# A change to a kernel

A Trainium2 kernel in raw Bass. Each change is traced through the code before it is run; then its result is given, and at the end why.

## The inputs

From the reference program:

~~~python
kernel_name = 'mk_lm_tower_d4_tok_ids512_r4_db50ca'
~~~

The reference program's inputs, by name, type and shape:

~~~text
x: int32 [16, 128]
L0_tok_token_emb_table: float32 [512, 120]
L0_tok_type_emb_table: float32 [5, 8]
L0_tok_ln_gamma: float32 [128]
L0_tok_ln_beta: float32 [128]
L0_attn_ln1_g: float32 [128]
L0_attn_ln1_b: float32 [128]
L0_attn_Wq: float32 [128, 128]
L0_attn_bq: float32 [128]
L0_attn_Wk: float32 [128, 128]
L0_attn_bk: float32 [128]
L0_attn_Wv: float32 [128, 128]
L0_attn_bv: float32 [128]
L0_attn_Wo: float32 [128, 128]
L0_attn_bo: float32 [128]
L0_attn_ln2_g: float32 [128]
L0_attn_ln2_b: float32 [128]
L0_attn_W1: float32 [128, 512]
L0_attn_b1: float32 [512]
L0_attn_W2: float32 [512, 128]
L0_attn_b2: float32 [128]
L0_ffn_Wr: float32 [128, 8]
L0_ffn_br: float32 [8]
L0_ffn_W1: float32 [8, 128, 512]
L0_ffn_b1: float32 [8, 512]
L0_ffn_W2: float32 [8, 512, 128]
L0_ffn_b2: float32 [8, 128]
L1_attn_Wq: float32 [256, 128]
L1_attn_Wk: float32 [256, 128]
L1_attn_Wv: float32 [256, 128]
L1_attn_Ww: float32 [256, 128]
L1_attn_Wbeta: float32 [8, 128]
L1_attn_bbeta: float32 [8]
L1_attn_Wg: float32 [8, 128]
L1_attn_bg: float32 [8]
L1_attn_Wo: float32 [128, 256]
L1_ffn_Wg: float32 [128, 32]
L1_ffn_W1: float32 [32, 128, 128]
L1_ffn_b1: float32 [32, 128]
L1_ffn_W2: float32 [32, 128, 128]
L1_ffn_b2: float32 [32, 128]
L2_attn_wq: float32 [128, 1024]
L2_attn_bq: float32 [1024]
L2_attn_wk: float32 [128, 1024]
L2_attn_bk: float32 [1024]
L2_attn_wv: float32 [128, 1024]
L2_attn_bv: float32 [1024]
L2_attn_score_w: float32 [256, 1]
L2_attn_score_b: float32 [1]
L2_attn_fc_w: float32 [1024, 128]
L2_attn_fc_b: float32 [128]
L2_attn_ln_g: float32 [128]
L2_attn_ln_b: float32 [128]
L2_ffn_Wr: float32 [128, 8]
L2_ffn_br: float32 [8]
L2_ffn_W1: float32 [8, 128, 128]
L2_ffn_b1: float32 [8, 128]
L2_ffn_W2: float32 [8, 128, 128]
L2_ffn_b2: float32 [8, 128]
L3_attn_Wqk: float32 [128, 256]
L3_attn_bqk: float32 [256]
L3_attn_lepe_w: float32 [128, 1, 3]
L3_attn_lepe_b: float32 [128]
L3_ffn_router_w: float32 [64, 128]
L3_ffn_bias_corr: float32 [64]
L3_ffn_Wg: float32 [64, 128, 160]
L3_ffn_Wu: float32 [64, 128, 160]
L3_ffn_Wd: float32 [64, 160, 128]
L3_ffn_sWg: float32 [128, 128]
L3_ffn_sWu: float32 [128, 128]
L3_ffn_sWd: float32 [128, 128]
~~~

## The kernel

This version passes the check below. Parts that the changes do not touch are left out, as marked.

~~~python
import math
from contextlib import ExitStack
import concourse.bass as bass
from concourse import mybir
f32 = mybir.dt.float32
f16 = mybir.dt.float16
i32 = mybir.dt.int32
u32 = mybir.dt.uint32
ALU = mybir.AluOpType
ACT = mybir.ActivationFunctionType
AX = mybir.AxisListType
T = 128
B = 16
D = 128
EPS = 1e-5
class Own:
    def __init__(self, engine, sem, first=0):
        self.engine, self.sem, self.at = engine, sem, first
# ... lines 19 to 26 left out
    def sb(self, name, shape, dt=f32):
        return self.ctx.enter_context(self.nc.sbuf_tensor(name, shape, dt))
    def ps(self, name, shape, dt=f32):
        return self.ctx.enter_context(self.nc.psum_tensor(name, shape, dt))
    def sem(self, name):
        handle = self.nc.alloc_semaphore(name=name)
        Space.used.append(handle)
        return handle
# ... lines 35 to 103 left out
def constants_and_embedding(nc, W, K):
    with Space(nc) as s:
# ... lines 106 to 111 left out
        part = s.sb("part", [T, B, 8])
# ... lines 113 to 161 left out
        self.ident = s.sb("ident", [T, T])
        self.ones = s.sb("ones", [T, T])
        self.up_to = s.sb("up_to", [T, T])
        self.before = s.sb("before", [T, T])
        self.after = s.sb("after", [T, T])
# ... lines 167 to 173 left out
def causal_linear_attention_block(nc, W, K, xin, x2):
    HEADS, DH = 8, 16
    HALF = HEADS // 2
    with Space(nc) as s:
# ... lines 178 to 215 left out
        p_t, p_qk, p_v, p_n, p_at, p_o = (s.ps("a0_p_" + n, [T, 512]) for n in ("t", "qk", "v", "n", "at", "o"))
        num = p_n[:, 0:HEADS * (DH + 1)].rearrange("t (h e) -> t h e", h=HEADS)
        hs_ready, t_ps, h1t_ready, qk_ps, v_ps, xb_ready, neg_ready, ex_ready, qk_ready, v_ready, n_ps, at_ready, \
            att_ps, att_ready, o_ps, x2_ready, ones_ready, own = (s.sem("a0_" + n) for n in (
# ... lines 220 to 227 left out
        with nc.Block() as block:
# ... lines 229 to 255 left out
            def _(v):
# ... lines 257 to 275 left out
                def finish(b):
                    v.wait_ge(o_ps, b + 1)
# ... lines 278 to 301 left out
            def _(act):
                def transposed(n):
                    act.wait_ge(t_ps, n + 1)
                    nc.scalar.activation(h1t[:], p_t[:, 0:T], ACT.Copy).then_inc(h1t_ready, 1)
# ... lines 306 to 313 left out
                def finish(b):
                    act.wait_ge(att_ps, b + 1)
                    nc.scalar.activation(att[:], p_at[:, 0:T], ACT.Copy).then_inc(att_ready, 1)
# ... lines 317 to 327 left out
            def _(pe):
                def transpose_in(n, p):
                    pe.wait_ge(hs_ready, n + 1)
                    nc.tensor.transpose(p_t[:, 0:T], hs[:, p], K.ident[:]).then_inc(t_ps, 1)
# ... lines 332 to 346 left out
                def transpose_out(b):
                    pe.wait_ge(at_ready, b + 1)
                    nc.tensor.transpose(p_at[:, 0:T], at_[:], K.ident[:]).then_inc(att_ps, 1)
                def project_out(b):
                    pe.wait_ge(att_ready, b + 1)
                    pe.wait_ge(x2_ready, b + 1)
                    nc.tensor.matmul(p_o[:, 0:D], att[:], wo[:], start=True, stop=True).then_inc(o_ps, 1)
# ... lines 354 to 382 left out
def dense_ffn_block(nc, W, K, x2):
    CH = 4
    with Space(nc) as s:
# ... lines 386 to 407 left out
        hid = s.sb("f_hid", [T, CH, 2, T])
        p_x = s.ps("f_p_x", [T, 4, T])
        p_y = [s.ps(f"f_p_y{p}", [T, 4, T]) for p in range(2)]
        p_h = s.ps("f_p_h", [T, CH, 2, T])
        hs_ready, t_ps, h2t_ready, h_ps, hid_ready, y_ps, y_done, base_ready = (s.sem("f_" + n) for n in (
            "hs_ready", "t_ps", "h2t_ready", "h_ps", "hid_ready", "y_ps", "y_done", "base_ready"))
        with nc.Block() as block:
            @block.gpsimd
            def _(g):
                def tokens(n, p):
                    g.wait_ge(t_ps, n + 1)
                    g.tensor_copy(hs[:, p], h2[:, bass.ds(2 * n, 2), :]).then_inc(hs_ready, 1)
# ... lines 420 to 437 left out
            def _(act):
                def transposed(n, p):
                    act.wait_ge(t_ps, n + 3)
                    nc.scalar.activation(h2t[:, p], p_x[:, 0:2], ACT.Copy).then_inc(h2t_ready, 1)
                def body(b, p, first, last):
                    for c in range(CH):
                        act.wait_ge(h_ps, 2 * b + c // 2 + 1)
                        nc.scalar.activation(hid[:, c], p_h[:, c], ACT.Relu, bias=b1[:, c:c + 1]).then_inc(hid_ready, 1)
# ... lines 446 to 479 left out
SLOTS = 128
# ... lines 481 to 483 left out
        self.experts, self.picks, self.tiles = experts, picks, tiles
# ... lines 485 to 487 left out
        self.expert_of = s.sb(name + "_expert_of", [1, tiles], i32)
def router_logits_block(nc, name, K, xn, xn_dram, w_dram, experts, logits, bias_dram=None):
    Q = 4
    with Space(nc) as s:
# ... lines 492 to 494 left out
        p_t = [s.ps(f"{name}_p_t{k}", [D, Q, T]) for k in range(B // Q)]
        p_l = [s.ps(f"{name}_p_l{k}", [T, 512]) for k in range(B // Q)]
        stored, loads, t_ps, xt_ready, l_ps = (s.sem(name + "_" + n) for n in (
            "stored", "loads", "t_ps", "xt_ready", "l_ps"))
        n_loads = 32 if bias_dram is not None else 16
        with nc.Block() as block:
# ... lines 501 to 527 left out
            def _(act):
                for k in range(B // Q):
                    act.wait_ge(t_ps, k + 1)
                    nc.scalar.activation(xt[:, Q * k:Q * k + Q, :], p_t[k][:], ACT.Copy).then_inc(xt_ready, 1)
# ... lines 532 to 542 left out
def sort_block(nc, name, K, route, index, chosen=None, capacity=None):
    E, P, NT = route.experts, route.picks, route.tiles
    COLS = B * E
    NB = max(1, COLS // 512)
    with Space(nc) as s:
# ... lines 548 to 587 left out
            who_ps, own, filled = (s.sem(name + "_" + n) for n in (
                "consts", "mask_ready", "rank_ps", "cnt_ps", "col_ps", "col_ready", "cum_ps", "passed_ready",
                "te_ps", "cur_ready", "hots", "hots_used", "who_ps", "own", "filled"))
        with nc.Block() as block:
# ... lines 592 to 606 left out
            def _(v):
# ... lines 608 to 687 left out
                def turn(i, p):
                    v.wait_ge(hots_used, i + 1)
                    nc.vector.tensor_copy(cur[:, p], columns[:, :, bass.ds(i * R, R)]).then_inc(cur_ready, 1)
# ... lines 691 to 731 left out
class ExpertWeights:
    def __init__(self, s, name, experts, chunks, w1, b1_t, w2, b2):
        E, CH = experts, chunks
# ... lines 735 to 754 left out
def expert_tiles_block(nc, name, K, route, xn_dram, o_dram, weights):
    E, NT, CH = route.experts, route.tiles, weights.chunks
    w1a, w2a, b1a, b2a = weights.w1, weights.w2, weights.b1, weights.b2
    U = 4
    TURNS = NT // U
    assert NT % (2 * U) == 0
    with Space(nc) as s:
        who2 = s.sb(name + "_who2", [SLOTS, 2, U], i32)
        xg = s.sb(name + "_xg", [SLOTS, 2, U, D])
# ... lines 764 to 767 left out
        hid = s.sb(name + "_hid", [T, U, CH, SLOTS])
        ob = s.sb(name + "_ob", [SLOTS, U, D])
        p_t = [s.ps(f"{name}_p_t{u}", [T, 4, SLOTS]) for u in range(U)]
        p_h = [s.ps(f"{name}_p_h{u}", [T, 4, SLOTS]) for u in range(U)]
        stored = [s.sem(f"{name}_stored{half}") for half in range(U // 2)]
        who_ready, w_ready, t_ps, xgt_ready, h_ps, hid_ready, o_ps, ob_ready = (
# ... lines 774 to 776 left out
        with nc.Block() as block:
            @block.gpsimd
            def _(g):
                for u in range(U):
                    g.sem_inc(t_ps[u], 2)
                def turn(i, p):
                    for u in range(U):
                        g.wait_ge(t_ps[u], i + 1)
                        g.tensor_copy(who2[:, p, u:u + 1], route.who[:, bass.ds(U * i + u, 1)]).then_inc(who_ready[u], 1)
                        g.wait_ge(who_ready[u], i + 1)
                        g.nop(nofuse=True)
                        g.indirect_dma_start(out=xg[:, p, u, :], out_offset=None, in_=xn_dram,
                                             in_offset=bass.IndirectOffsetOnAxis(ap=who2[:, p, u:u + 1], axis=0)
# ... lines 790 to 792 left out
            def _(sp):
                for u in range(U):
                    sp.sem_inc(ob_ready[u], 1)
                def turn(i, p):
                    for half in range(U // 2):
                        pair = slice(2 * half, 2 * half + 2)
                        for u in (2 * half, 2 * half + 1):
                            sp.wait_ge(ob_ready[u], i + 2)
                        sp.dma_start(o_dram[bass.ds((U * i + 2 * half) * SLOTS, 2 * SLOTS), :].rearrange(
                            "(u p) c -> p u c", p=SLOTS), ob[:, pair, :]).then_inc(stored[half], 16)
# ... lines 803 to 806 left out
            def _(pe):
                pe.wait_ge(weights.loads, weights.count)
                def turn(i, p):
                    for u in range(U):
                        pe.wait_ge(gathered[p][u], 8 * (i - p) + 16)
                        pe.wait_ge(ob_ready[u], i + 1)
                        nc.tensor.transpose(p_t[u][:, 0], xg[:, p, u, :], K.ident[:]).then_inc(t_ps[u], 1)
                    for u in range(U):
                        pe.wait_ge(w_ready[u], i + 1)
                        pe.wait_ge(xgt_ready[u], i + 1)
                        for c in range(CH):
                            last = nc.tensor.matmul(p_h[u][:, c], w1b[:, p, u, c * T:(c + 1) * T], xgt[:, u, :],
                                                    start=True, stop=True)
                        last.then_inc(h_ps[u], 1)
                    for u in range(U):
                        e = pe.value_load(route.expert_of[0:1, bass.ds(U * i + u, 1)], min_val=0, max_val=E - 1)
                        for c in range(CH):
                            pe.wait_ge(hid_ready[u], CH * i + c + 1)
                            last = nc.tensor.matmul(p_t[u][:, 3], hid[:, u, c],
                                                    w2a[:, bass.ds(e, 1), c * D:(c + 1) * D].rearrange(
                                                        "p e n -> p (e n)"), start=c == 0, stop=c == CH - 1)
                        last.then_inc(o_ps[u], 1)
                turns(pe, TURNS, turn)
            @block.scalar
            def _(act):
                def turn(i, p):
                    for u in range(U):
                        act.wait_ge(t_ps[u], i + 3)
                        nc.scalar.activation(xgt[:, u, :], p_t[u][:, 0], ACT.Copy).then_inc(xgt_ready[u], 1)
                    for u in range(U):
                        act.wait_ge(h_ps[u], i + 1)
                        for c in range(CH):
                            nc.scalar.activation(hid[:, u, c], p_h[u][:, c], ACT.Relu,
# ... lines 840 to 842 left out
            def _(v):
# ... lines 844 to 846 left out
                def fetch(n, p, early):
                    for u in range(U):
                        if not early:
                            v.wait_ge(ob_ready[u], n)
                        e = v.value_load(route.expert_of[0:1, bass.ds(U * n + u, 1)], min_val=0, max_val=E - 1)
                        nc.vector.tensor_copy(b1b[:, p, u, :], b1a[:, bass.ds(e, 1), :].rearrange("p e k -> p (e k)"))
                        nc.vector.tensor_copy(b2b[:, p, u, :], b2a[:, bass.ds(e, 1), :].rearrange("p e n -> p (e n)"))
                        nc.vector.tensor_copy(w1b[:, p, u, :], w1a[:, bass.ds(e, 1), :].rearrange("p e n -> p (e n)")
                                              ).then_inc(w_ready[u], 1)
                def body(b, p, first, last):
                    if not last:
                        fetch(b + 1, 1 - p, first)
                    for u in range(U):
                        v.wait_ge(o_ps[u], b + 1)
                        v.wait_ge(stored[u // 2], 16 * b + 16)
                        nc.vector.tensor_tensor(ob[:, u, :], p_t[u][:, 3], b2b[:, p, u, :], ALU.add).then_inc(ob_ready[u], 1)
                sequences(v, body, lambda: fetch(0, 0, True), count=TURNS)
def combine_block(nc, name, K, route, o_dram, n_seq, beside=None):
    P = route.picks
    R = n_seq * P
    TURNS = B // (2 * n_seq)
    with Space(nc) as s:
# ... lines 869 to 872 left out
        got = [[s.sem(f"{name}_got{u}_{r}") for r in range(R)] for u in range(2)]
# ... lines 874 to 876 left out
        with nc.Block() as block:
            @block.gpsimd
            def _(g):
                for u in range(2):
                    g.sem_inc(used[u], 1)
                with g.Fori(0, TURNS) as i:
                    for u in range(2):
                        g.wait_ge(used[u], i + 1)
                        g.tensor_copy(at[:, u, :], dest_c[:, bass.ds((2 * i + u) * R, R)]).then_inc(at_ready[u], 1)
                        g.wait_ge(at_ready[u], i + 1)
                        g.nop(nofuse=True)
                        for r in range(R):
                            g.indirect_dma_start(out=og[:, u, r, :], out_offset=None, in_=o_dram,
                                                 in_offset=bass.IndirectOffsetOnAxis(ap=at[:, u, r:r + 1], axis=0)
# ... lines 891 to 896 left out
            def _(v):
                if beside is not None:
                    beside.start(v)
                with v.Fori(0, TURNS) as i:
                    for u in range(2):
                        if beside is not None:
                            beside.step(v, i, u)
                        for r in range(R):
# ... lines 905 to 910 left out
                            ins = nc.vector.scalar_tensor_tensor(out=K.h[:, b, :], in0=og[:, u, r, :],
                                                                 scalar=gate_c[:, bass.ds(n, 1)], in1=K.h[:, b, :],
# ... lines 913 to 918 left out
def top1_experts(nc, W, K, name, experts, chunks, soft_gate):
    NT = 8 * -(-(NTOK // SLOTS + experts - 1) // 8)
    xn_dram = nc.dram_tensor(name + "_xn_dram", (NTOK, D), f32, kind="Internal").ap()
    o_dram = nc.dram_tensor(name + "_o_dram", (NT * SLOTS, D), f32, kind="Internal").ap()
    with Space(nc) as s:
        route = Route(s, name, experts, 1, NT)
        weights = ExpertWeights(s, name, experts, chunks, W[name + "_W1"], W[name + "_b1_t"], W[name + "_W2"],
                                W[name + "_b2"])
        with Space(nc) as s2:
            xn = s2.sb(name + "_xn", [T, B, D])
            logits = s2.sb(name + "_logits", [T, B, experts])
            layer_norm_block(nc, name + "_ln", K.h, xn)
            router_logits_block(nc, name + "_r", K, xn, xn_dram, W[name + "_Wr"], experts, logits, W[name + "_br"])
# ... lines 932 to 934 left out
            low = s2.sb(name + "_low", [T, B, experts])
# ... lines 936 to 939 left out
            with nc.Block() as block:
# ... lines 941 to 946 left out
                def _(v):
                    chain = Own(v, own)
                    if soft_gate:
                        chain.done(nc.vector.tensor_reduce(out=total[:], in_=logits[:], axis=AX.X, op=ALU.max))
                        nc.vector.tensor_tensor(low[:], logits[:], per_row(total[:], experts),
# ... lines 952 to 971 left out
def householder_attention(nc, W, K):
# ... lines 973 to 981 left out
    with Space(nc) as s:
# ... lines 983 to 998 left out
        with Space(nc) as s2:
# ... lines 1000 to 1006 left out
            with nc.Block() as block:
# ... lines 1008 to 1036 left out
                def _(act):
                    def transposed(n, p):
                        act.wait_ge(t_ps, n + 3)
                        nc.scalar.activation(xts[:, p], p_t[p][:, 0:T], ACT.Copy)
                        nc.scalar.activation(xt[:, n, :], p_t[p][:, 0:T], ACT.Copy).then_inc(xts_ready, 1)
                    def body(b, p, first, last):
# ... lines 1043 to 1045 left out
                        nc.scalar.activation(kv[:, b], p_kv[p][:], ACT.Copy).then_inc(kv_done, 1)
                    sequences(act, body, lambda: transposed(0, 0))
                @block.tensor
                def _(pe):
                    def transpose_in(n, p):
                        pe.wait_ge(xs_ready, n + 1)
                        nc.tensor.transpose(p_t[p][:, 0:T], xs[:, p], K.ident[:]).then_inc(t_ps, 1)
# ... lines 1053 to 1067 left out
        with Space(nc) as s2:
            sq = s2.sb("a1_sq", [T, B, F])
            with nc.Block() as block:
                @block.gpsimd
                def _(g):
                    half = slice(B // 2, B)
                    g.tensor_tensor(out=sq[:, half], in0=wn[:, half], in1=wn[:, half], op=ALU.mult).then_inc(squared, 1)
                @block.vector
                def _(v):
                    half = slice(0, B // 2)
# ... lines 1078 to 1106 left out
def diagonal_products(nc, s, K, wn, bg, wt, diag_dram):
    NH, DH, PER, CK = 8, 32, 4, 32
    NC = T // CK
    with Space(nc) as s:
# ... lines 1111 to 1113 left out
        p_t = [s.ps(f"a1d_p_t{u}", [T, 4, T]) for u in range(2)]
        p_d = s.ps("a1d_p_d", [T, PER, 512])
        pd = p_d[:, :, 0:2 * CK].rearrange("t j (g i) -> t j g i", g=2)
        ws_ready, bws_ready, t_ps, wts_ready, d_ps, neg_ready, kept, stored = (s.sem("a1d_" + n) for n in (
            "ws_ready", "bws_ready", "t_ps", "wts_ready", "d_ps", "neg_ready", "kept", "stored"))
        with nc.Block() as block:
# ... lines 1120 to 1148 left out
            def _(act):
                with act.Fori(0, B // 2) as i:
                    for p in range(2):
# ... lines 1152 to 1154 left out
                        nc.scalar.activation(wts[:, p], p_t[p][:], ACT.Copy).then_inc(wts_ready, 1)
                        nc.scalar.activation(wt[:, b], p_t[p][:], ACT.Copy).then_inc(kept, 1)
            @block.tensor
            def _(pe):
                def transposes(n, p):
# ... lines 1160 to 1162 left out
                    for k in range(4):
                        last = nc.tensor.transpose(p_t[p][:, k], ws[:, p, k // 2, (k % 2) * T:(k % 2 + 1) * T], K.ident[:])
                    last.then_inc(t_ps, 1)
                def body(b, p, first, last):
# ... lines 1167 to 1171 left out
                    for c in range(NC):
                        t = slice(CK * c, CK * c + CK)
                        for g in range(2):
                            for j in range(PER):
                                r = slice(DH * j, DH * j + DH)
# ... lines 1177 to 1183 left out
            def _(sp):
                with sp.Fori(0, B // 2) as i:
                    sp.wait_ge(neg_ready, 2 * i + 4)
                    sp.dma_start(diag_dram[bass.ds(i * 2 * NH, 2 * NH)].rearrange("p t c -> t p c"),
                                 neg[:, bass.ds(2 * i, 2)].rearrange("t u h c -> t (u h) c")).then_inc(stored, 16)
# ... lines 1189 to 1230 left out
def solve_and_attend(nc, W, K, wkv, wq, wo, head_rows, xt, kv, wn, bg, wt, inv_dram):
# ... lines 1232 to 1234 left out
    with Space(nc) as s:
# ... lines 1236 to 1261 left out
        o_ps, at_ready, att_ps, att_ready, h_ps, h_done = (s.sem("a1s_" + n) for n in (
            "o_ps", "at_ready", "att_ps", "att_ready", "h_ps", "h_done"))
        with nc.Block() as block:
            @block.sync
            def _(sp):
                def load(n, p):
                    sp.dma_start(xs[:, p], inv_dram[bass.ds(n * NH, NH)].rearrange("p t c -> t p c")).then_inc(x_in[p], 16)
# ... lines 1269 to 1300 left out
            def _(v):
                def step(b, k):
                    c, x = divmod(k, 2)
                    t = slice(CK * c, CK * c + CK)
# ... lines 1305 to 1320 left out
                def body(b, p, first, last):
# ... lines 1322 to 1342 left out
                    v.wait_ge(o_ps, b + 1)
# ... lines 1344 to 1349 left out
            def _(act):
                def step(b, k):
                    c, x = divmod(k, 2)
                    t = slice(CK * c, CK * c + CK)
                    act.wait_ge(ch_ps[1], ST * b + k + 1)
                    nc.scalar.activation((uu if x else rr)[t, 1], p_c[1][t, x], ACT.Copy).then_inc(ch_done[1], 1)
                def project(n, r, first):
# ... lines 1357 to 1359 left out
                    nc.scalar.activation(qkv[:, r], p_q[:, 0:3], ACT.Copy).then_inc(qkv_ready[r], 1)
                def low(n, p, r):
                    act.wait_ge(l_ps[r], n + 1)
                    nc.scalar.activation(lo[:, p, r, :, CK:T], p_l[:, :, CK:T], ACT.Copy, scale=-1.0).then_inc(l_ready[r], 1)
                def finish(b):
                    act.wait_ge(att_ps, b + 1)
                    nc.scalar.activation(att[:], p_o[:, 2:4], ACT.Copy).then_inc(att_ready, 1)
# ... lines 1367 to 1371 left out
                def body(b, p, first, last):
# ... lines 1373 to 1391 left out
                    for r in range(2):
                        act.wait_ge(ut_ps[r], b + 1)
                        nc.scalar.activation(ut[:, r], p_c[r][:, 2], ACT.Copy, scale=-1.0).then_inc(ut_ready[r], 1)
                sequences(act, body, lambda: products(0, 0, True), finish)
            @block.tensor
            def _(pe):
                def project(n, r, first):
                    if r or not first:
                        pe.wait_ge(qkv_ready[1 - r], n + r)
                    cols = slice(r * T, (r + 1) * T)
# ... lines 1402 to 1431 left out
                def right_side(b, p, c):
                    t = slice(CK * c, CK * c + CK)
# ... lines 1434 to 1449 left out
                def solve(b, p, c, loaded):
                    t = slice(CK * c, CK * c + CK)
# ... lines 1452 to 1466 left out
                def transpose_out(b):
                    pe.wait_ge(at_ready, b + 1)
                    for r in range(2):
                        last = nc.tensor.transpose(p_o[:, 2 + r], at_[:, r], K.ident[:])
# ... lines 1471 to 1479 left out
                def body(b, p, first, last):
# ... lines 1481 to 1512 left out
                    for r in range(2):
                        pe.wait_ge(ch_done[r], ST * b + ST)
                        nc.tensor.transpose(p_c[r][:, 2], uu[:, r], K.ident[:]).then_inc(ut_ps[r], 1)
# ... lines 1516 to 1529 left out
                    last_.then_inc(o_ps, 1)
                sequences(pe, body, lambda: products(0, 0, True), finish)
def capacity_experts(nc, W, K):
    E, P = 32, 2
    CAP = math.ceil(1.25 * NTOK * P / E)
    REST = CAP - SLOTS
    assert 4 * REST == SLOTS
# ... lines 1537 to 1540 left out
    with Space(nc) as s:
        route = Route(s, name, E, P, NT)
# ... lines 1543 to 1582 left out
        capacity_tiles_block(nc, name + "_x", K, route, xn_dram, o_dram, weights, REST)
# ... lines 1584 to 1599 left out
def capacity_tiles_block(nc, name, K, route, xn_dram, o_dram, weights, rest):
    E = route.experts
    w1a, w2a, b1a, b2a = weights.w1, weights.w2, weights.b1, weights.b2
    CAP = SLOTS + rest
    U = 4
    TURNS = E // U
    with Space(nc) as s:
        who2 = s.sb(name + "_who2", [SLOTS, 2, U + 1], i32)
        xg = s.sb(name + "_xg", [SLOTS, 2, U + 1, D])
        xgt = s.sb(name + "_xgt", [D, U, CAP])
        w1b = s.sb(name + "_w1b", [D, 2, U, T])
        hid = s.sb(name + "_hid", [T, U, CAP])
        ob = s.sb(name + "_ob", [SLOTS, U, 2, D])
        p_t = [s.ps(f"{name}_p_t{u}", [D, 512]) for u in range(U)]
        p_o = [s.ps(f"{name}_p_o{u}", [SLOTS, 4, D]) for u in range(U)]
        who_ready, w_ready, t_ps, xgt_ready, h_ps, hid_ready, o_ps, ob_ready, stored = (
            [s.sem(f"{name}_{n}{u}") for u in range(U)] for n in (
                "who_ready", "w_ready", "t_ps", "xgt_ready", "h_ps", "hid_ready", "o_ps",
                "ob_ready", "stored"))
        gathered = [[s.sem(f"{name}_gathered{p}_{u}") for u in range(U + 1)] for p in range(2)]
        rest_who_ready, rest_ready = (s.sem(name + "_" + n) for n in ("rest_who_ready", "rest_ready"))
        with nc.Block() as block:
            @block.gpsimd
            def _(g):
                for u in range(U):
                    g.sem_inc(t_ps[u], 2)
                def turn(i, p):
                    def gather(u, tile, which):
                        g.tensor_copy(who2[:, p, u:u + 1], route.who[:, bass.ds(tile, 1)]).then_inc(which, 1)
                        g.wait_ge(which, i + 1)
                        g.nop(nofuse=True)
                        g.indirect_dma_start(out=xg[:, p, u, :], out_offset=None, in_=xn_dram,
                                             in_offset=bass.IndirectOffsetOnAxis(ap=who2[:, p, u:u + 1], axis=0)
# ... lines 1633 to 1640 left out
            def _(sp):
                def turn(i, p):
                    for u in range(U):
                        row = (U * i + u) * CAP
                        sp.wait_ge(ob_ready[u], i + 2)
                        sp.dma_start(o_dram[bass.ds(row, SLOTS), :], ob[:, u, 0, :]).then_inc(stored[u], 16)
                        sp.dma_start(o_dram[bass.ds(row + SLOTS, rest), :], ob[0:rest, u, 1, :]).then_inc(stored[u], 16)
# ... lines 1648 to 1651 left out
            def _(pe):
                for u in range(U):
                    pe.sem_inc(ob_ready[u], 1)
                pe.wait_ge(weights.loads, weights.count)
                def turn(i, p):
                    pe.wait_ge(gathered[p][U], 8 * (i - p) + 16)
                    nc.tensor.transpose(p_t[0][:, SLOTS:2 * SLOTS], xg[:, p, U, :], K.ident[:])
                    for u in range(U):
                        pe.wait_ge(gathered[p][u], 8 * (i - p) + 16)
                        nc.tensor.transpose(p_t[u][:, 0:SLOTS], xg[:, p, u, :], K.ident[:]).then_inc(t_ps[u], 1)
                    for u in range(U):
                        pe.wait_ge(w_ready[u], i + 1)
                        pe.wait_ge(xgt_ready[u], i + 1)
                        pe.wait_ge(rest_ready, i + 1)
                        nc.tensor.matmul(p_t[u][:, 256:256 + CAP], w1b[:, p, u, :], xgt[:, u, :], start=True,
                                         stop=True).then_inc(h_ps[u], 1)
                    for u in range(U):
                        pe.wait_ge(hid_ready[u], i + 1)
                        pe.wait_ge(ob_ready[u], i + 1)
                        w2 = w2a[:, bass.ds(U * i + u, 1), :].rearrange("p e n -> p (e n)")
                        nc.tensor.matmul(p_o[u][0:SLOTS, 0], hid[:, u, 0:SLOTS], w2, start=True, stop=True)
                        nc.tensor.matmul(p_o[u][0:rest, 1], hid[:, u, SLOTS:CAP], w2, start=True,
                                         stop=True).then_inc(o_ps[u], 1)
                turns(pe, TURNS, turn)
            @block.scalar
            def _(act):
                act.wait_ge(weights.loads, weights.count)
                def turn(i, p):
                    for u in range(U):
                        act.wait_ge(t_ps[u], i + 3)
                        nc.scalar.activation(xgt[:, u, 0:SLOTS], p_t[u][:, 0:SLOTS], ACT.Copy).then_inc(xgt_ready[u], 1)
                        if u == 0:
                            nc.scalar.activation(xgt[:, :, SLOTS:CAP], p_t[0][:, SLOTS:2 * SLOTS].rearrange(
                                "c (u r) -> c u r", u=U), ACT.Copy).then_inc(rest_ready, 1)
                    for u in range(U):
                        act.wait_ge(h_ps[u], i + 1)
                        nc.scalar.activation(hid[:, u, :], p_t[u][:, 256:256 + CAP], ACT.Relu,
                                             bias=b1a[:, bass.ds(U * i + u, 1), 0]).then_inc(hid_ready[u], 1)
                turns(act, TURNS, turn)
            @block.vector
            def _(v):
# ... lines 1693 to 1695 left out
                def fetch(n, p):
                    for u in range(U):
                        nc.vector.tensor_copy(w1b[:, p, u, :], w1a[:, bass.ds(U * n + u, 1), :].rearrange("p e n -> p (e n)")
                                              ).then_inc(w_ready[u], 1)
                def body(b, p, first, last):
                    if not last:
                        fetch(b + 1, 1 - p)
                    for u in range(U):
                        v.wait_ge(o_ps[u], b + 1)
                        v.wait_ge(stored[u], 32 * b + 32)
                        b2 = b2a[:, bass.ds(U * b + u, 1), :].rearrange("p e n -> p (e n)")
                        nc.vector.tensor_tensor(ob[:, u, 0, :], p_o[u][:, 0], b2, ALU.add)
                        nc.vector.tensor_tensor(ob[0:rest, u, 1, :], p_o[u][0:rest, 1], b2a[0:rest, bass.ds(U * b + u, 1), :]
                                                .rearrange("p e n -> p (e n)"), ALU.add).then_inc(ob_ready[u], 1)
                sequences(v, body, lambda: fetch(0, 0), count=TURNS)
def layer2_attention(nc, W, K):
    NH = 8
    with Space(nc) as s:
# ... lines 1714 to 1730 left out
        loads, x_ps, xs_ready, v_ps, vs_ready, o_ps, at_ready, y_ps, pick_ready, base_ready, own = (
            s.sem("a2_" + n) for n in ("loads", "x_ps", "xs_ready", "v_ps", "vs_ready", "o_ps", "at_ready", "y_ps",
                                       "pick_ready", "base_ready", "own"))
        vals = p_v[:, 0:NH * B].rearrange("d (h b) -> d h b", h=NH)
        with nc.Block() as block:
# ... lines 1736 to 1748 left out
            def _(v):
                chain = Own(v, own)
                nc.vector.tensor_copy(pick[:], K.ident[0:B, 0:B].unsqueeze(2).to_broadcast([B, B, T])
# ... lines 1752 to 1758 left out
                v.wait_ge(o_ps, 1)
# ... lines 1760 to 1766 left out
            def _(pe):
# ... lines 1768 to 1778 left out
                last.then_inc(o_ps, 1)
# ... lines 1780 to 1792 left out
def rope_attention(nc, W, K):
    NH, DH = 16, 8
    PAIRS = B // 2
    with Space(nc) as s:
# ... lines 1797 to 1820 left out
        p_t = s.ps("a3_p_t", [D, 4, T])
# ... lines 1822 to 1828 left out
        loads, diag_ready, pads, xs_ready, xt_ps, xp_ready, qk_ps, neg_ready, exp_ready, qk_ready, ro_ready, kv_ps, \
            kvm_ready, qt_ps, qt_ready, o_ps, done, own_a, own_b, base_ready = (s.sem("a3_" + n) for n in (
                "loads", "diag_ready", "pads", "xs_ready", "xt_ps", "xp_ready", "qk_ps", "neg_ready", "exp_ready",
                "qk_ready", "ro_ready", "kv_ps", "kvm_ready", "qt_ps", "qt_ready", "o_ps", "done", "own_a",
# ... lines 1833 to 1837 left out
        with nc.Block() as block:
# ... lines 1839 to 1847 left out
            def _(g):
                def tokens(n, p, early):
                    if not early:
                        g.wait_ge(kv_ps, n - 1)
                    g.tensor_copy(xs[:, p], xn[:, bass.ds(2 * n, 2), :]).then_inc(xs_ready, 1)
# ... lines 1853 to 1861 left out
            def _(v):
# ... lines 1863 to 1887 left out
                def body(b, p, first, last):
# ... lines 1889 to 1897 left out
                    v.wait_ge(o_ps, b + 1)
# ... lines 1899 to 1905 left out
                    nc.vector.tensor_tensor(K.h[:, bass.ds(2 * b, 2), :], K.h[:, bass.ds(2 * b, 2), :], at_[:],
# ... lines 1907 to 1910 left out
                for k in range(3):
                    ins = nc.vector.tensor_scalar(diag[:, k], K.ident[:], taps[:, k:k + 1], None, ALU.mult)
# ... lines 1913 to 1916 left out
            def _(act):
                def transposed(n, p):
                    act.wait_ge(xt_ps, n + 1)
                    nc.scalar.activation(xp[:, p, :, 1:T + 1], p_x[:, 0:2], ACT.Copy).then_inc(xp_ready, 1)
# ... lines 1921 to 1926 left out
                def body(b, p, first, last):
# ... lines 1928 to 1930 left out
                    nc.scalar.activation(qt[:], p_t[:], ACT.Copy).then_inc(qt_ready, 1)
# ... lines 1932 to 1936 left out
            def _(pe):
                def transpose_in(n, p):
                    pe.wait_ge(xs_ready, n + 1)
                    for u in range(2):
                        last = nc.tensor.transpose(p_x[:, u], xs[:, p, u], K.ident[:])
# ... lines 1942 to 1951 left out
                def body(b, p, first, last):
# ... lines 1953 to 1961 left out
                    for u in range(2):
                        nc.tensor.transpose(p_t[:, 2 * u], qk[:, p, u, 0], K.ident[:])
                        last_ = nc.tensor.transpose(p_t[:, 2 * u + 1], ro[:, p, u, 0], K.ident[:])
# ... lines 1965 to 1976 left out
                    last_.then_inc(o_ps, 1)
# ... lines 1978 to 1982 left out
class SharedExpert:
    TURNS = B // 2
    def __init__(self, nc, s, name, W, K, xn):
        self.nc, self.W, self.K, self.xn = nc, W, K, xn
# ... lines 1987 to 1990 left out
        self.sg = s.sb(name + "_sg", [D, 2, T])
        self.hid = s.sb(name + "_hid", [D, 2, T])
        self.p_t = s.ps(name + "_p_t", [D, 4, T])
# ... lines 1994 to 1996 left out
            self.done = (s.sem(name + "_" + n) for n in ("loads", "xs_ready", "xt_ps", "xt_ready", "gu_ps", "sg_ready",
                                                         "hid_ready", "y_ps", "done"))
# ... lines 1999 to 2004 left out
    def step(self, v, i, k):
        nc, h = self.nc, self.K.h
        if k == 0:
            v.wait_ge(self.done, i + 1)
            nc.vector.tensor_copy(self.xs[:], self.xn[:, bass.ds(2 * i, 2), :]).then_inc(self.xs_ready, 1)
        elif k == 1:
            v.wait_ge(self.sg_ready, i + 1)
            nc.vector.tensor_tensor(self.hid[:], self.sg[:], self.p_gu[:, 1], ALU.mult).then_inc(self.hid_ready, 1)
        else:
            v.wait_ge(self.y_ps, i + 1)
            nc.vector.tensor_tensor(h[:, bass.ds(2 * i, 2), :], h[:, bass.ds(2 * i, 2), :], self.p_y[:, 0:2],
                                    ALU.add).then_inc(self.done, 1)
    def scalar(self, act):
        nc = self.nc
        with act.Fori(0, self.TURNS) as i:
            act.wait_ge(self.xt_ps, i + 1)
            nc.scalar.activation(self.xt[:], self.p_t[:, 0:2], ACT.Copy).then_inc(self.xt_ready, 1)
            act.wait_ge(self.gu_ps, i + 1)
            nc.scalar.activation(self.sg[:], self.p_gu[:, 0], ACT.Silu).then_inc(self.sg_ready, 1)
    def tensor(self, pe):
        nc = self.nc
        pe.wait_ge(self.loads, 48)
        with pe.Fori(0, self.TURNS) as i:
            pe.wait_ge(self.xs_ready, i + 1)
            for n in range(2):
                last = nc.tensor.transpose(self.p_t[:, n], self.xs[:, n], self.K.ident[:])
# ... lines 2031 to 2036 left out
            for n in range(2):
                last = nc.tensor.matmul(self.p_y[:, n], self.hid[:, n], self.wd[:], start=True, stop=True)
            last.then_inc(self.y_ps, 1)
def grouped_router_block(nc, name, W, K, xn, xn_dram, route, index, scores):
    E, P, G, KEEP = route.experts, route.picks, 8, 4
# ... lines 2042 to 2048 left out
        which = s.sb(name + "_which", [T, B, 8], u32)
# ... lines 2050 to 2053 left out
        corr_in, iota_ready, exp_ready, own = (s.sem(name + "_" + n) for n in ("corr_in", "iota_ready", "exp_ready", "own"))
# ... lines 2055 to 2093 left out
                chain.done(nc.vector.tensor_scalar(gmask[:], gmask[:], BIG, -BIG, ALU.mult, ALU.add))
                chain.done(nc.vector.tensor_tensor(groups, groups, gmask[:].rearrange("t b g -> t (b g)").unsqueeze(2)
                                                   .to_broadcast([T, B * G, PER]), ALU.add))
                for b in range(B):
                    ins = nc.vector.max(top[:, b, :], biased[:, b, :])
                chain.done(ins)
                for b in range(B):
                    ins = nc.vector.max_index(which[:, b, :], top[:, b, :], biased[:, b, :])
                chain.done(ins)
                chain.done(nc.vector.tensor_copy(index[:], which[:, :, 0:P]))
def gated_tiles_block(nc, name, K, route, xn_dram, o_dram, wgu, wd0, wd1, wgu_in, wd_in, H):
    E, NT = route.experts, route.tiles
    REST = H - T
    U = 4
    TURNS = NT // U
    assert NT % (2 * U) == 0
    with Space(nc) as s:
        who2 = s.sb(name + "_who2", [SLOTS, 2, U], i32)
        xg = s.sb(name + "_xg", [SLOTS, 2, U, D])
# ... lines 2113 to 2119 stand in the diff
        stored = [s.sem(f"{name}_stored{v}") for v in range(U // 2)]
        who_ready, t_ps, xgt_ready, h_ps, sg_ready, hid_ready, ht_ps, ht_ready, o_ps, ob_ready = (
# ... lines 2122 to 2127 stand in the diff
            def _(g):
                for u in range(U):
                    g.sem_inc(t_ps[u], 2)
                def turn(i, p):
                    for u in range(U):
                        g.wait_ge(t_ps[u], i + 1)
                        g.tensor_copy(who2[:, p, u:u + 1], route.who[:, bass.ds(U * i + u, 1)]).then_inc(who_ready[u], 1)
                        g.wait_ge(who_ready[u], i + 1)
                        g.nop(nofuse=True)
                        g.indirect_dma_start(out=xg[:, p, u, :], out_offset=None, in_=xn_dram,
                                             in_offset=bass.IndirectOffsetOnAxis(ap=who2[:, p, u:u + 1], axis=0)
                                             ).then_inc(gathered[p][u], 16)
                turns(g, TURNS, turn)
# ... lines 2141 to 2147 stand in the diff
                        at = route.expert_of[0:1, bass.ds(U * i + len(experts), 1)]
                        experts.append(pe.value_load(at, min_val=0, max_val=E - 1))
                    read_expert()
                    for u in range(U):
                        pe.wait_ge(gathered[p][u], 8 * (i - p) + 16)
                        pe.wait_ge(ob_ready[u], i + 1)
                        nc.tensor.transpose(p_t[u][:, 0], xg[:, p, u, :], K.ident[:]).then_inc(t_ps[u], 1)
                    for u in range(U):
                        pe.wait_ge(xgt_ready[u], i + 1)
                        nc.tensor.matmul(p_h[u][:, 0:2 * H], xgt[:, u, :],
                                         wgu[:, bass.ds(experts[u], 1)].rearrange("c e n -> c (e n)"), start=True,
                                         stop=True).then_inc(h_ps[u], 1)
                        if u < U - 1:
# ... lines 2161 to 2176 stand in the diff
                def turn(i, p):
                    for u in range(U):
                        act.wait_ge(t_ps[u], i + 3)
                        nc.scalar.activation(xgt[:, u, :], p_t[u][:, 0], ACT.Copy).then_inc(xgt_ready[u], 1)
# ... lines 2181 to 2190 stand in the diff
                for half in range(U // 2):
# ... lines 2192 to 2198 stand in the diff
                                                ALU.mult).then_inc(hid_ready[u], 1)
                    for u in range(U):
                        v.wait_ge(o_ps[u], i + 1)
                        v.wait_ge(stored[u // 2], 16 * i + 16)
                        nc.vector.tensor_copy(ob[:, u, :], p_t[u][:, 3]).then_inc(ob_ready[u], 1)
                turns(v, TURNS, turn)
            @block.sync
            def _(sp):
                def turn(i, p):
                    for half in range(U // 2):
                        pair = slice(2 * half, 2 * half + 2)
                        for u in (2 * half, 2 * half + 1):
                            sp.wait_ge(ob_ready[u], i + 2)
                        sp.dma_start(o_dram[bass.ds((U * i + 2 * half) * SLOTS, 2 * SLOTS), :].rearrange(
                            "(u p) c -> p u c", p=SLOTS), ob[:, pair, :]).then_inc(stored[half], 16)
                turns(sp, TURNS, turn)
                for half in range(U // 2):
                    sp.wait_ge(stored[half], 16 * TURNS + 16)
def grouped_experts(nc, W, K):
    E, P, H = 64, 6, 160
    NT = 8 * -(-(NTOK * P // SLOTS + E - 1) // 8)
    name = "L3_ffn"
    xn_dram = nc.dram_tensor(name + "_xn_dram", (NTOK, D), f32, kind="Internal").ap()
    o_dram = nc.dram_tensor(name + "_o_dram", (NT * SLOTS, D), f32, kind="Internal").ap()
    with Space(nc) as s:
        route = Route(s, name, E, P, NT)
        wgu = s.sb(name + "_wgu", [D, E, 2 * H])
        wd0 = s.sb(name + "_wd0", [T, E, D])
        wgu_in = s.sem(name + "_wgu_in")
        wd_in = s.sem(name + "_wd_in")
        xn = s.sb(name + "_xn", [T, B, D])
        with Space(nc) as s2:
            layer_norm_block(nc, name + "_ln", K.h, xn)
            index = s2.sb(name + "_index", [T, B, P])
            scores = s2.sb(name + "_scores", [T, B, E])
            grouped_router_block(nc, name + "_g", W, K, xn, xn_dram, route, index, scores)
            with nc.Block() as block:
                @block.sync
                def _(sp):
                    sp.dma_start(wgu[:, :, 0:H], W["L3_ffn_Wg"].rearrange("e c n -> c e n")).then_inc(wgu_in, 16)
# ... lines 2239 to 2251 stand in the diff
                chain.done(nc.vector.tensor_reduce(out=total[:], in_=route.gate[:], axis=AX.X, op=ALU.add))
                chain.done(nc.vector.tensor_scalar(total[:], total[:], 1e-20, None, ALU.add))
                chain.done(nc.vector.reciprocal(total[:], total[:]))
                chain.done(nc.vector.tensor_tensor(route.gate[:], route.gate[:], per_row(total[:], P), ALU.mult))
        gated_tiles_block(nc, name + "_x", K, route, xn_dram, o_dram, wgu, wd0, wd1, wgu_in, wd_in, H)
        with Space(nc) as s3:
            combine_block(nc, name + "_c", K, route, o_dram, 1, SharedExpert(nc, s3, name + "_sh", W, K, xn))
    end_of_layer(nc)
def tower_program(nc, W, out):
    with Space(nc) as s:
        K = Constants(nc, s)
        constants_and_embedding(nc, W, K)
        layer0_attention(nc, W, K)
        top1_experts(nc, W, K, "L0_ffn", 8, 4, False)
        householder_attention(nc, W, K)
        capacity_experts(nc, W, K)
        layer2_attention(nc, W, K)
# ... lines 2269 to 2305 left out
    W = {}
    for name, a in arrays.items():
        W[name] = nc.dram_tensor("in_" + name, a.shape, mybir.dt.from_np(a.dtype), kind="ExternalInput").ap()
    out = nc.dram_tensor("out", (B, T, D), f32, kind="ExternalOutput").ap()
    tower_program(nc, W, out)
    got = run_bass_kernel_spmd(nc, [{"in_" + n: a for n, a in arrays.items()}], core_ids=[0])
    return got.results[0]["out"]
~~~

## The check

Each version is built for the chip and then run in the instruction-level simulator with its race detector on. The run must end, and the outputs must be finite and agree with the reference within bounds. A version can fail by a data race, a semaphore race, a deadlock, NaN or inf, wrong values, a read of memory that it has not written, or a refusal by the build. The simulator fills memory that was never written with NaN and refuses most reads of bytes that still belong to an earlier tile.

## Change 1, to the kernel above

~~~diff
--- before.py
+++ after.py
@@ -2113,7 +2113,9 @@
         xgt = s.sb(name + "_xgt", [D, U, SLOTS])
         sg = s.sb(name + "_sg", [SLOTS, U, H])
         hid = s.sb(name + "_hid", [SLOTS, U, H])
-        ht = s.sb(name + "_ht", [T, U, 2, SLOTS])
+        ht = s.sb(name + "_ht", [T, U, SLOTS])
+        rt = s.sb(name + "_rt", [T, SLOTS])
+        wd1b = s.sb(name + "_wd1b", [T, 2, D])
         ob = s.sb(name + "_ob", [SLOTS, U, D])
         p_t = [s.ps(f"{name}_p_t{u}", [T, 4, SLOTS]) for u in range(U)]
         p_h = [s.ps(f"{name}_p_h{u}", [SLOTS, 512]) for u in range(U)]
@@ -2122,6 +2124,7 @@
             [s.sem(f"{name}_{n}{u}") for u in range(U)] for n in (
                 "who_ready", "t_ps", "xgt_ready", "h_ps", "sg_ready", "hid_ready", "ht_ps", "ht_ready",
                 "o_ps", "ob_ready"))
+        rest_ps, rest_ready, wd1_ready = (s.sem(f"{name}_{n}") for n in ("rest_ps", "rest_ready", "wd1_ready"))
         gathered = [[s.sem(f"{name}_gathered{p}_{u}") for u in range(U)] for p in range(2)]
         with nc.Block() as block:
             @block.gpsimd
@@ -2141,7 +2144,7 @@
             @block.tensor
             def _(pe):
                 pe.wait_ge(wgu_in, 32)
-                pe.wait_ge(wd_in, 32)
+                pe.wait_ge(wd_in, 80)
                 def turn(i, p):
                     experts = []
                     def read_expert():
@@ -2161,16 +2164,17 @@
                             read_expert()
                     for u in range(U):
                         pe.wait_ge(hid_ready[u], i + 1)
-                        nc.tensor.transpose(p_t[u][:, 1], hid[:, u, 0:T], K.ident[:])
-                        nc.tensor.transpose(p_t[u][0:REST, 2], hid[:, u, T:H], K.ident[:]).then_inc(ht_ps[u], 1)
+                        nc.tensor.transpose(p_t[u][:, 1], hid[:, u, 0:T], K.ident[:]).then_inc(ht_ps[u], 1)
+                    nc.tensor.transpose(p_t[0][:, 2], hid[:, :, T:H], K.ident[:]).then_inc(rest_ps, 1)
+                    pe.wait_ge(wd1_ready, i + 1)
+                    pe.wait_ge(rest_ready, i + 1)
+                    for u in range(U):
+                        part = slice(REST * u, REST * u + REST)
+                        nc.tensor.matmul(p_t[u][:, 3], rt[part, :], wd1b[part, p], start=True, stop=False)
                     for u in range(U):
                         pe.wait_ge(ht_ready[u], i + 1)
-                        nc.tensor.matmul(p_t[u][:, 3], ht[:, u, 0],
-                                         wd0[:, bass.ds(experts[u], 1)].rearrange("p e n -> p (e n)"), start=True,
-                                         stop=False)
-                        nc.tensor.matmul(p_t[u][:, 3], ht[0:REST, u, 1],
-                                         wd1[:, bass.ds(experts[u], 1)].rearrange("p e n -> p (e n)"), start=False,
-                                         stop=True).then_inc(o_ps[u], 1)
+                        nc.tensor.matmul(p_t[u][:, 3], ht[:, u], wd0[:, bass.ds(experts[u], 1)].rearrange("p e n -> p (e n)"),
+                                         start=False, stop=True).then_inc(o_ps[u], 1)
                 turns(pe, TURNS, turn)
             @block.scalar
             def _(act):
@@ -2181,10 +2185,11 @@
                     for u in range(U):
                         act.wait_ge(h_ps[u], i + 1)
                         nc.scalar.activation(sg[:, u, :], p_h[u][:, 0:H], ACT.Silu).then_inc(sg_ready[u], 1)
+                    act.wait_ge(rest_ps, i + 1)
+                    nc.scalar.activation(rt[:], p_t[0][:, 2], ACT.Copy).then_inc(rest_ready, 1)
                     for u in range(U):
                         act.wait_ge(ht_ps[u], i + 1)
-                        nc.scalar.activation(ht[:, u, 0], p_t[u][:, 1], ACT.Copy)
-                        nc.scalar.activation(ht[0:REST, u, 1], p_t[u][0:REST, 2], ACT.Copy).then_inc(ht_ready[u], 1)
+                        nc.scalar.activation(ht[:, u], p_t[u][:, 1], ACT.Copy).then_inc(ht_ready[u], 1)
                 turns(act, TURNS, turn)
             @block.vector
             def _(v):
@@ -2192,7 +2197,13 @@
                     v.sem_inc(stored[half], 16)
                 for u in range(U):
                     v.sem_inc(ob_ready[u], 1)
+                v.wait_ge(wd_in, 80)
                 def turn(i, p):
+                    for u in range(U):
+                        part = slice(REST * u, REST * u + REST)
+                        e = v.value_load(route.expert_of[0:1, bass.ds(U * i + u, 1)], min_val=0, max_val=E - 1)
+                        last = nc.vector.tensor_copy(wd1b[part, p], wd1[part, bass.ds(e, 1)].rearrange("p e n -> p (e n)"))
+                    last.then_inc(wd1_ready, 1)
                     for u in range(U):
                         v.wait_ge(sg_ready[u], i + 1)
                         nc.vector.tensor_tensor(hid[:, u, :], sg[:, u, :], p_h[u][:, H:2 * H],
@@ -2239,13 +2250,14 @@
                     sp.dma_start(wgu[:, :, H:2 * H], W["L3_ffn_Wu"].rearrange("e c n -> c e n")).then_inc(wgu_in, 16)
                     sp.dma_start(wd0[:], W["L3_ffn_Wd"][:, 0:T, :].rearrange("e p n -> p e n")).then_inc(wd_in, 16)
             sort_block(nc, name + "_sort", K, route, index, chosen=scores)
-        wd1 = s.sb(name + "_wd1", [H - T, E, D])
+        wd1 = s.sb(name + "_wd1", [T, E, D])
         total = s.sb(name + "_total", [T, B])
         own = s.sem(name + "_own")
         with nc.Block() as block:
             @block.sync
             def _(sp):
-                sp.dma_start(wd1[:], W["L3_ffn_Wd"][:, T:H, :].rearrange("e p n -> p e n")).then_inc(wd_in, 16)
+                for part in range(0, T, H - T):
+                    sp.dma_start(wd1[part:part + H - T], W["L3_ffn_Wd"][:, T:H, :].rearrange("e p n -> p e n")).then_inc(wd_in, 16)
             @block.vector
             def _(v):
                 chain = Own(v, own)
~~~

### Trace

1. The hunks, in order.
 - Allocation: `ht` shrinks from [T, U, 2, SLOTS] to [T, U, SLOTS]. `rt` [T, SLOTS] and `wd1b` [T, 2, D] are new.
 - Semaphores `rest_ps`, `rest_ready`, `wd1_ready` are added.
 - PE start: the `wd_in` wait goes from 32 to 80.
 - PE turn: one transpose per u into `p_t[u][:, 1]`. One joint transpose of `hid[:, :, T:H]` into `p_t[0][:, 2]`. Four K=32 matmuls open the groups in `p_t[u][:, 3]`, and four K=128 matmuls close them.
 - ACT: one copy of `p_t[0][:, 2]` to `rt`, then four copies of `p_t[u][:, 1]` to `ht`.
 - DVE: a wait for `wd_in` 80, and per turn four register loads and four 32-partition copies into `wd1b`.
 - Loading: `wd1` becomes [T, E, D], filled by four DMAs.

2. Sizes. H = 160, T = 128, REST = 32, U = 4. `ht` goes from 4096 to 2048 bytes per partition, `rt` adds 512 and `wd1b` adds 1024, a net of -512. `wd1` was 64*128*4 = 32768 bytes per partition on 32 partitions, and the allocator reserved those bytes on all 128 partitions. It costs the same now. PSUM is unchanged: `p_t` four banks and `p_h` four banks, each tile 2048 bytes. Space is not a fault.

3. Do the loads reach 80? `wd0` adds 16. `for part in range(0, T, H - T)` gives 0, 32, 64, 96, four DMAs of 16. The sum is 80, and it is reached only when all five have landed. Each DMA writes `wd1[part:part + 32]` with dim 0 as the partition, from rows T:H of `Wd`. All 128 partitions are written before DVE passes `v.wait_ge(wd_in, 80)`.

4. Is the joint transpose legal and in the right order? `hid[:, :, T:H]` is [128, 4, 32], with an element step of 160 between u. Flattened, column 32u + r is hid of tile u, element 128 + r. The output is 128 by 128, and row 32u + r of `p_t[0][:, 2]` carries it. `rt[part, :]` with part 32u..32u+31 is therefore the right left operand for tile u. The operand has two free dimensions, which an engine access pattern can hold. Whether the builder wants a flat operand for a transpose is not visible. All four `hid_ready[u]` waits stand before it.

5. Are the K=32 matmuls legal? Both operands start at partition 32u: 0, 32, 64, 96, which are the row-tile positions the Trainium skill's TensorE page allows. `diagonal_products` slices by `DH * j`, reaching 96 too. Different row tiles of one tiling mode may not write one bank and quadrant at once. Here tile u writes bank `p_t[u]`, one bank each, so the row tiles stay apart.

6. Does the accumulation hold? In bank `p_t[u]` the order on PE is: transpose to column block 0, then to column block 1, for u = 0 also to block 2, then `start=True` to block 3, then `start=False` to block 3. No other start falls in that bank between the last two. The sum is rest part plus wd0 part, as before.

7. `wd1b` reuse. Turn i = 0 writes slot 0, turn 1 slot 1, turn 2 slot 0 again. DVE enters turn 2 after `v.wait_ge(o_ps[u], i + 1)` of turns 0 and 1 for every u. `o_ps[u]` comes from the closing matmul, which follows all opening matmuls on PE, and MATMULs complete in program order. Slot 0 is free. The read is covered by `pe.wait_ge(wd1_ready, i + 1)`. One increment on the last of four DVE copies covers the earlier three, since the DVE queue is strict FIFO. The expert read is that of tile U*i + u, the same index as `experts[u]`.

8. `rt` and `ht` reuse. ACT writes `rt` in turn i after `rest_ps` i + 1. PE issues that transpose after the opening matmuls of turn i - 1, so their reads are over. `ht[:, u]` is rewritten after `ht_ps[u]` i + 1, which is later than the closing matmul of turn i - 1. Both close.

9. Is there a cycle? Turn 0: DVE copies `wd1b` and increments `wd1_ready` without waiting on PE. ACT produces `sg`, DVE `hid`, PE transposes and raises `ht_ps` and `rest_ps`. ACT waits for `rest_ps` 1, copies, raises `rest_ready` to 1, and goes on to `ht`. PE waits for `wd1_ready` 1 and `rest_ready` 1, opens, then waits for `ht_ready[u]`. Nothing waits backwards. No deadlock in turn 0, a middle turn or the last.

10. Who touches bank `p_t[u]` when? In the old code `pe.wait_ge(ht_ready[u], i + 1)` stood before both writes of `p_t[u][:, 3]`, so ACT had finished `p_t[u][:, 1]` and block 2. Now the first write is `nc.tensor.matmul(p_t[u][:, 3], rt[part, :], wd1b[part, p], start=True, stop=False)`, behind only `wd1_ready` and `rest_ready`. Does `rest_ready` cover the reads of `p_t[u][:, 1]`? It is raised by `nc.scalar.activation(rt[:], p_t[0][:, 2], ACT.Copy)`, which ACT issues before the loop holding `nc.scalar.activation(ht[:, u], p_t[u][:, 1], ACT.Copy)`. It covers only the rest copy and what ACT issued before it.

11. Turn 0 by hand. `rest_ready` becomes 1. ACT next needs `ht_ps[0]` >= 1, already met because that transpose precedes the rest transpose on PE, and starts reading `p_t[0][:, 1]`. PE is released by the same increment and writes `p_t[0][:, 3]`, then `p_t[1][:, 3]`, `p_t[2][:, 3]`, `p_t[3][:, 3]`, while ACT works through blocks 1 of those banks. `ht_ready[u]` is awaited only afterwards.

12. Do different columns save it? Block 1 is bytes 512..1023 and block 3 is 1536..2047 of the same 2048-byte bank, over all four quadrants. The PSUM page of the Trainium skill says that a TensorE write and a ScalarE read of one bank and quadrant collide even at disjoint columns, and that guarding is by bank × quadrant (by bank is the simple version), not by address. The kernel elsewhere keeps to that: in `dense_ffn_block` ACT waits for `h_ps` by `c // 2`, one count per bank of `p_h`. The pair is unordered in every turn.

13. Other bank accesses. The rest transpose into `p_t[0][:, 2]` comes before any `ht` copy, because ACT waits for `rest_ps` first. The DVE read of `p_t[u][:, 3]` waits for `o_ps[u]`, after the last PE write of that bank, and the next turn's transpose waits for `ob_ready[u]`. These are ordered.

14. Weighing. The numbers, counts, space and reuse hold. The certain finding is PE's opening matmul into bank `p_t[u]` against ACT's copy out of `p_t[u][:, 1]`, unordered from turn 0. A lesser doubt is the builder's view of the two-dimensional free pattern in the transpose. The forecast is a data race in the form of a PSUM bank conflict.

Verdict before the run: it fails with a data race (chance of passing: 7 in 100).

### Result

The version was refused by the build.

~~~text
AssertionError: matmul: the stationary operand (lhsT) lowers to [[640, 128], [160, 4], [1, 32]], which must be a [K, M] pattern with exactly one free dimension (got 3 dims including the partition dim); slice or rearrange lhsT so its free dims merge (the compiler back end: "RHS AP can only have one free dimension")
  line 2144, in gated_tiles_block: @block.tensor
  line 2178, in _: turns(pe, TURNS, turn)
  line 47, in turns: turn(2 * i + p, p)
  line 2168, in turn: nc.tensor.transpose(p_t[0][:, 2], hid[:, :, T:H], K.ident[:]).then_inc(rest_ps, 1)
~~~

## Trying a fix

The build refuses the joint transpose because its stationary operand `hid[:, :, T:H]` lowers to three dimensions. A row of `hid` holds U * H = 640 elements. The slice takes 4 runs at step 160, each 32 long, and 32 is not 160, so the free dimensions cannot merge. Change 1 introduced that slice; the per-tile slices had one free dimension. The repair must put the four rests side by side, so DVE writes them into a dense [SLOTS, T] tile, which keeps the single transpose. The other PE operands printed in the change are flat. Steps 10 to 12 hold as well: the opening matmul writes bank `p_t[u]` before `ht_ready[u]`, while ACT may still read column block 1. That wait must precede the opening matmul.

~~~diff
--- before.py
+++ after.py
@@ -2113,5 +2113,6 @@
         xgt = s.sb(name + "_xgt", [D, U, SLOTS])
         sg = s.sb(name + "_sg", [SLOTS, U, H])
-        hid = s.sb(name + "_hid", [SLOTS, U, H])
+        hid = s.sb(name + "_hid", [SLOTS, U, T])
+        hr = s.sb(name + "_hr", [SLOTS, U * REST])
         ht = s.sb(name + "_ht", [T, U, SLOTS])
         rt = s.sb(name + "_rt", [T, SLOTS])
@@ -2166,12 +2167,12 @@
                         pe.wait_ge(hid_ready[u], i + 1)
                         nc.tensor.transpose(p_t[u][:, 1], hid[:, u, 0:T], K.ident[:]).then_inc(ht_ps[u], 1)
-                    nc.tensor.transpose(p_t[0][:, 2], hid[:, :, T:H], K.ident[:]).then_inc(rest_ps, 1)
+                    nc.tensor.transpose(p_t[0][:, 2], hr[:], K.ident[:]).then_inc(rest_ps, 1)
                     pe.wait_ge(wd1_ready, i + 1)
                     pe.wait_ge(rest_ready, i + 1)
                     for u in range(U):
                         part = slice(REST * u, REST * u + REST)
+                        pe.wait_ge(ht_ready[u], i + 1)
                         nc.tensor.matmul(p_t[u][:, 3], rt[part, :], wd1b[part, p], start=True, stop=False)
                     for u in range(U):
-                        pe.wait_ge(ht_ready[u], i + 1)
                         nc.tensor.matmul(p_t[u][:, 3], ht[:, u], wd0[:, bass.ds(experts[u], 1)].rearrange("p e n -> p (e n)"),
                                          start=False, stop=True).then_inc(o_ps[u], 1)
@@ -2207,5 +2208,7 @@
                     for u in range(U):
                         v.wait_ge(sg_ready[u], i + 1)
-                        nc.vector.tensor_tensor(hid[:, u, :], sg[:, u, :], p_h[u][:, H:2 * H],
+                        nc.vector.tensor_tensor(hr[:, REST * u:REST * u + REST], sg[:, u, T:H], p_h[u][:, H + T:2 * H],
+                                                ALU.mult)
+                        nc.vector.tensor_tensor(hid[:, u, :], sg[:, u, 0:T], p_h[u][:, H:H + T],
                                                 ALU.mult).then_inc(hid_ready[u], 1)
                     for u in range(U):
~~~

`hr` lowers to one free dimension of 128, with tile u in columns 32u to 32u + 31, as `rt[part, :]` expects. `hid` loses the 512 bytes per partition that `hr` takes. Both products precede the `hid_ready[u]` increment in the in-order DVE queue. ACT raises `ht_ready[u]` after only `ht_ps` and `rest_ps`, so the moved wait makes no cycle. A remaining risk is the K=32 opening followed by a K=128 closing matmul in one bank. Chance of passing: 85 in 100.

The patched version passed the check.

The run confirms that the dense `hr` builds and that the patched version is correct under the check; it was not run on a chip. The patch cures the refusal. No run tested the moved `ht_ready[u]` wait alone. The patch keeps the joint transpose, and each opening matmul now waits for ScalarE's copy from its bank. "after only `ht_ps` and `rest_ps`" omits ScalarE's earlier `t_ps` and `h_ps` waits, which close no cycle.

## Why change 1 failed

The message states the deciding rule: a stationary operand is a [K, M] pattern with exactly one free dimension. The data of a transpose is that operand, because by the Trainium skill's TensorE page it computes `in.T @ identity` and a matmul computes `lhsT.T @ rhs`. Before the change, `hid[:, u, 0:T]` and `hid[:, u, T:H]` each fixed u.

On a chip. The build refuses this version, so no program exists and nothing reaches a chip.

The trace in hindsight. Step 4 reached the right operand, with its element step of 160, and then let it go: "The operand has two free dimensions, which an engine access pattern can hold." That assumed that the general pattern of an engine operand also holds for a stationary operand. Step 14 ranked the doubt below the race, although a build refusal comes before any simulated access.

The race of steps 10 to 12 follows from the code, but no run reported it: the first version was never simulated, and the patched version waits for `ht_ready[u]` before each opening matmul.

Step 7 rested the shared `wd1_ready` increment on FIFO order. The model of held instructions on the VectorE page of the Trainium skill agrees here: the copies for u = 1, 2 and 3 each start in another quadrant than the copy before, so each waits for all earlier Vector instructions, and the last one starts only when the first three have finished. Step 7's conclusion stands.

To carry over. When several TensorE transposes are joined into one over a slice of a wider tile, write out the data operand's steps and counts. It is the stationary operand, as the `lhsT` of any matmul is, and by the message its free dimensions must merge into one. For that the outer step must equal the inner step times the inner count; here it was 160 against 1 * 32.
